# A change to a kernel

A Trainium2 kernel in raw Bass. Each change is traced through the code before it is run; then its result is given, and at the end why.

## The inputs

From the reference program:

~~~python
kernel_name = 'mk_lm_tower_d2_tok_ids1024_r4_724232'
~~~

The reference program's inputs, by name, type and shape:

~~~text
x: int32 [8, 256]
L0_tok_symbol_table: float32 [250, 256]
L0_tok_level_emb: float32 [4, 256]
L0_tok_prec_emb: float32 [7, 256]
L0_tok_scale_weights: float32 [5]
L0_tok_freq_adjust: float32 [128]
L0_tok_comb_weights: float32 [5]
L0_attn_w: float32 [256]
L0_attn_u: float32 [256]
L0_attn_mix_k: float32 [256]
L0_attn_mix_v: float32 [256]
L0_attn_mix_r: float32 [256]
L0_attn_Wk: float32 [256, 256]
L0_attn_Wv: float32 [256, 256]
L0_attn_Wr: float32 [256, 256]
L0_attn_Wo: float32 [256, 256]
L0_ffn_w1: float32 [1024, 256]
L0_ffn_conv_w: float32 [1024, 1, 3]
L0_ffn_conv_b: float32 [1024]
L0_ffn_w2: float32 [256, 1024]
L1_attn_w_attn: float32 [256, 768]
L1_attn_b_attn: float32 [768]
L1_attn_w_proj: float32 [256, 256]
L1_attn_b_proj: float32 [256]
L1_ffn_clip_x: float32 [1]
L1_ffn_clip_down: float32 [1]
L1_ffn_w_gate: float32 [704, 256]
L1_ffn_w_up: float32 [704, 256]
L1_ffn_w_down: float32 [256, 704]
~~~

## The kernel

This version passes the check below. Parts that the changes do not touch are left out, as marked.

~~~python
from contextlib import ExitStack
import numpy as np
import concourse.bass as bass
from concourse import mybir
F32, BF16, I32 = mybir.dt.float32, mybir.dt.bfloat16, mybir.dt.int32
ALU, ACT, AX = mybir.AluOpType, mybir.ActivationFunctionType, mybir.AxisListType
P = 128
B, S, D = 8, 256, 256
TT = S // P
DC = D // P
V = 250
HID, HC = 1024, 8
# ... lines 13 to 30 left out
        self.eng, self.sem, self.base, self.n, self.total = eng, sem, 0, 0, 0
# ... lines 32 to 52 left out
def tower(nc, d, out):
    ctx = ExitStack()
    with ctx:
        def sb(name, shape, dt=F32):
            return ctx.enter_context(nc.sbuf_tensor(name, shape, dt))
        def sem(name):
            return ctx.enter_context(nc.semaphore(name))
# ... lines 60 to 100 left out
        h3 = sb("h3", [P, B * TT, D])
# ... lines 102 to 109 left out
        early = Arena(h3[:].rearrange("p a b -> p (a b)"))
# ... lines 111 to 200 left out
        clips = sb("clips", [P, 2])
# ... lines 202 to 204 left out
        TB = 512
# ... lines 206 to 209 left out
        outb = room.take([2, 4, D])
        xr = outb[:, 0]
        NTB = B * S // TB
# ... lines 213 to 216 left out
        ld_att = sem("ld_att")
# ... lines 218 to 237 left out
        a_xn = sem("a_xn")
        a_xT = sem("a_xT")
        a_xTs = sem("a_xTs")
        a_xd = sem("a_xd")
        a_mix = sem("a_mix")
        a_mixr = sem("a_mixr")
        a_k = sem("a_k")
        a_v = sem("a_v")
        a_r = sem("a_r")
        a_t = [sem(f"a_t{i}") for i in range(4)]
        a_e = [sem(f"a_e{i}") for i in range(5)]
        a_q = sem("a_q")
        a_n = sem("a_n")
        a_rw = sem("a_rw")
        a_o = sem("a_o")
        f_sum = sem("f_sum")
        f_mean = sem("f_mean")
        f_w = sem("f_w")
        f_var = sem("f_var")
        f_rstd = sem("f_rstd")
        f_xq = sem("f_xq")
        f_xqT = sem("f_xqT")
        f_xqTs = sem("f_xqTs")
        f_dqr = sem("f_dqr")
        f_hid = [sem(f"f_hid{i}") for i in range(4)]
        f_deq = sem("f_deq")
        f_taps = sem("f_taps")
        f_conv = sem("f_conv")
        f_silu = sem("f_silu")
        f_hs = sem("f_hs")
        f_hr = sem("f_hr")
        f_cmax = sem("f_cmax")
        f_cmaxT = sem("f_cmaxT")
        f_s2 = sem("f_s2")
        f_s2r = sem("f_s2r")
        f_hq = sem("f_hq")
        f_o = sem("f_o")
        f_h = sem("f_h")
        g_var = sem("g_var")
        g_rstd = sem("g_rstd")
        g_xn = sem("g_xn")
        g_pre = sem("g_pre")
        g_free = sem("g_free")
        g_sum = sem("g_sum")
        g_xT = sem("g_xT")
        g_xTs = sem("g_xTs")
        g_q = sem("g_q")
        g_k = sem("g_k")
        g_v = sem("g_v")
        g_qs = sem("g_qs")
        g_ks = sem("g_ks")
        g_vs = sem("g_vs")
        g_s = sem("g_s")
        g_z = sem("g_z")
        g_tau = sem("g_tau")
        g_p = sem("g_p")
        g_pT = sem("g_pT")
        g_pTs = sem("g_pTs")
        g_y = sem("g_y")
        g_ys = sem("g_ys")
        g_o = sem("g_o")
        g_h = sem("g_h")
        g_flag = sem("g_flag")
        newton_chain = sem("newton_chain")
        again_chain = sem("again_chain")
        w_q8 = sem("w_q8")
        w_q8T = sem("w_q8T")
        i_col = sem("i_col")
        i_row = sem("i_row")
        i_max = sem("i_max")
        i_all = sem("i_all")
        i_x = sem("i_x")
        i_xT = sem("i_xT")
        i_xTs = sem("i_xTs")
        i_g = sem("i_g")
        i_u = sem("i_u")
        i_sg = sem("i_sg")
        i_gu = sem("i_gu")
        j_g = sem("j_g")
        j_gq = sem("j_gq")
# ... lines 318 to 323 stand in the diff
        LD_SMALL, LD_TOK, LD_MIX, LD_TERN, LD_ATT, LD_LATE = (16 * n for n in (6, 7, 2, 4, 9, 2))
        @block.sync
        def _(sp):
            for dst, src in ((tok8[:], d["x"]), (iota[:], d["iota"]),
                             (small[:, 0:5], d["comb"].partition_broadcast(P)),
                             (small[:, 5:10], d["scale"].partition_broadcast(P)),
                             (freqs[:, 0, :], d["freq"].partition_broadcast(P)),
                             (freqs[:, 1, :], d["math_freq"].partition_broadcast(P))):
                sp.dma_start(dst, src).then_inc(ld_small, 16)
            for dst, src in ((prec[:], d["prec"]), (prec_sel[:], d["prec_sel"]),
                             (sym[:], d["sym"].rearrange("c p n -> p c n")),
                             (lev[:], d["lev"]), (pe, d["pe"]), (ident[:], d["ident"]),
                             (tok_bc, d["x"].rearrange("b s -> (b s)").partition_broadcast(P))):
                sp.dma_start(dst, src).then_inc(ld_tok, 16)
            for dst, src in ((cols[:], d["cols"]), (wkvr[:], d["wkvr"])):
                sp.dma_start(dst, src).then_inc(ld_mix, 16)
            sp.wait_ge(lvl_done, 1)
            for j in range(4):
                sp.dma_start(lv_row[j:j + 1, :], lv8[:, 6, :]).then_inc(lvl_moved, 16)
            for dst, src in ((w1f[:], d["w1"]), (w2f[:], d["w2"]), (mask32, d["mask"]), (conv[:], d["conv"])):
                sp.dma_start(dst, src).then_inc(ld_tern, 16)
            for dst, src in ((wqk[:], d["wqk"]), (wv[:], d["wv"]), (bqk[:], d["bqk"]),
                             (v_bias[:], d["v_bias"].partition_broadcast(P)),
                             (wproj[:], d["wproj"]), (b_proj[:], d["b_proj"].partition_broadcast(P)),
                             (inv_k[:], d["inv_k"]), (wdf[:], d["wd"]),
                             (clips[:], d["clips"].partition_broadcast(P))):
                sp.dma_start(dst, src).then_inc(ld_att, 16)
            sp.wait_ge(f_h, B)
            for k in range(2):
# ... lines 353 to 359 stand in the diff
        @block.gpsimd
        def _(pool):
            pool.memset(neg_half[:], -0.5).then_inc(ones_set, 1)
            pool.wait_ge(ones_set, 1)
            for k in range(1, 5):
                pool.wait_ge(pe_scaled, k + 1)
                if k >= 2:
                    pool.wait_ge(pe_chain, k - 1)
                pool.tensor_tensor(pe[:, 0], pe[:, 0], pe[:, k], ALU.add).then_inc(pe_chain, 1)
            def mixer_rsqrt(b):
                pool.wait_ge(a_var, b + 1)
                pool.tensor_tensor(rstd[:], veps[:], neg_half[:], ALU.pow).then_inc(a_rstd, 1)
            def ternary_rsqrt(b):
                pool.wait_ge(f_var, b + 1)
                pool.tensor_tensor(rstd_f[:], veps_f[:], neg_half[:], ALU.pow).then_inc(f_rstd, 1)
            def mixer_receptance(b):
                pool.wait_ge(a_xd, b + 1)
                pool.tensor_tensor(xm[:, 2], xd[:], cols[:, 4, :].unsqueeze(2).broadcast_to([P, DC, S]), ALU.mult)\
                    .then_inc(pool_chain, 1)
                pool.wait_ge(pool_chain, 2 * b + 1)
                pool.tensor_tensor(xm[:, 2], xm[:, 2], xT[:, :, 0:S], ALU.add).then_inc(a_mixr, 1)
            def mixer_denominator(b):
                pool.wait_ge(a_q, b + 1)
                pool.wait_ge(a_e[2], b + 1)
                pool.tensor_tensor(no[:], e3[:], q_s[:, :, 0:S], ALU.mult).then_inc(pool_chain, 1)
                pool.wait_ge(a_e[3], b + 1)
                pool.wait_ge(pool_chain, 2 * b + 2)
                pool.tensor_tensor(no[:], no[:], e4[:], ALU.add).then_inc(a_n, 1)
            mixer_rsqrt(0)
            mixer_receptance(0)
            mixer_denominator(0)
            ternary_rsqrt(0)
            mixer_rsqrt(1)
            with pool.Fori(0, B - 2) as b:
                mixer_receptance(b + 1)
                mixer_denominator(b + 1)
                ternary_rsqrt(b + 1)
                mixer_rsqrt(b + 2)
            mixer_receptance(B - 1)
            mixer_denominator(B - 1)
            ternary_rsqrt(B - 1)
            def attention(first):
                def rsqrt(n):
                    pool.wait_ge(g_var, n)
                    pool.tensor_tensor(rstd[:], veps[:], neg_half[:], ALU.pow).then_inc(g_rstd, 1)
                def residual(b, i):
                    pool.wait_ge(g_q, i + 1)
                    pool.tensor_tensor(h3[:, bass.ds(b * TT, TT), :], h[:, bass.ds(b * TT, TT), :],
                                       b_proj[:].unsqueeze(1).broadcast_to([P, TT, D]), ALU.add)\
                        .then_inc(g_pre, 1)
                def row_sums(i):
                    pool.wait_ge(g_ys, i * QC + QC)
                    pool.tensor_tensor(ysum, ysum, yT, ALU.add).then_inc(g_sum, 1)
                rsqrt(2 * first + 1)
                rsqrt(2 * first + 2)
                residual(0, first)
                with pool.Fori(0, B - 2) as b:
                    rsqrt(2 * b + (2 * first + 3))
                    residual(b + 1, b + (first + 1))
                    row_sums(b + first)
                    rsqrt(2 * b + (2 * first + 4))
                residual(B - 1, first + B - 1)
                row_sums(first + B - 2)
                rsqrt(2 * first + 2 * B - 1)
                row_sums(first + B - 1)
                rsqrt(2 * first + 2 * B)
            attention(0)
            pool.wait_ge(g_flag, 1)
# ... lines 428 to 434 stand in the diff
        @block.scalar
        def _(act):
            act.wait_ge(sm_in, 1)
            act.activation(small[:, 0:10], small[:, 0:10], ACT.Exp).then_inc(sm_exp, 1)
            act.wait_ge(ld_mix, LD_MIX)
            act.activation(wneg[:], cols[:, 0, :], ACT.Exp).then_inc(wexp, 1)
            act.wait_ge(arg_ready, 1)
            act.activation(rnd, arg, ACT.Sin).then_inc(sin_done, 1)
            act.wait_ge(sm_ready, 1)
            for k in range(5):
                act.activation(pe[:, k], pe[:, k], ACT.Copy, scale=small[:, 5 + k:6 + k]).then_inc(pe_scaled, 1)
            def mixer_transposed(b):
                act.wait_ge(a_xT, b + 1)
                act.activation(xT[:, :, 1:S + 1], bank[1][:].rearrange("p (c s) -> p c s", c=DC),
                               ACT.Copy).then_inc(a_xTs, 1)
            def mixer_exponentials(b):
                for j, e in enumerate((e1, e2, e3, e4)):
                    act.wait_ge(a_t[j], b + 1)
                    act.activation(e[:], e[:], ACT.Exp).then_inc(a_e[j], 1)
                act.wait_ge(a_r, b + 1)
                act.activation(er[:], bank[3][:].rearrange("p (c s) -> p c s", c=DC), ACT.Exp,
                               scale=-1.0).then_inc(a_e[4], 1)
            def ternary_transposed(b):
                act.wait_ge(f_xqT, b + 1)
                act.activation(xqT[:], bank[7][:, 0:S].bitcast(BF16).rearrange("p (c s) -> p c s", c=DC),
                               ACT.Copy).then_inc(f_xqTs, 1)
                act.activation(dq_row[:], bank[7][:, S:2 * S], ACT.Copy).then_inc(f_dqr, 1)
            def silu(b):
                for m in range(HC):
                    if m % 2 == 0:
                        act.wait_ge(f_conv, b * 4 + (m // 2 + 1))
                    ins = act.activation(cv[:, m, :], bank[4 + m // 2][:, (m % 2) * S:(m % 2 + 1) * S], ACT.Silu,
                                         bias=conv[:, m, 3:4])
                ins.then_inc(f_silu, 1)
            def hidden_round(b):
                act.wait_ge(f_hs, b + 1)
                act.activation(cv[:], cv[:], ACT.Identity, bias=iota[:, 4:5]).then_inc(f_hr, 1)
            mixer_transposed(0)
            mixer_exponentials(0)
            for m in range(HC):
                for k in range(3):
                    ins = act.activation(taps[:, m, k, :], ident[:], ACT.Copy, scale=conv[:, m, k:k + 1])
            ins.then_inc(f_taps, 1)
            ternary_transposed(0)
            mixer_transposed(1)
            with act.Fori(0, B - 2) as b:
                mixer_exponentials(b + 1)
                silu(b)
                hidden_round(b)
                ternary_transposed(b + 1)
                mixer_transposed(b + 2)
            mixer_exponentials(B - 1)
# ... lines 487 to 492 stand in the diff
                   .then_inc(g_xTs, 1)
                for first, ready, dst, scale, done in ((0, g_q, qT, ATTN_SCALE, g_qs), (2, g_k, kT_s, 1.0, g_ks)):
                    act.wait_ge(ready, i + 1)
                    for m in range(QC):
                        ins = act.activation(dst[:, m, :], bank[first + m // 2][:, (m % 2) * S:(m % 2 + 1) * S],
                                             ACT.Identity, bias=bqk[:, first // 2, m:m + 1], scale=scale)
                    ins.then_inc(done, 1)
            def scores(i, n):
                act.wait_ge(g_s, i * H + (n + 1))
                act.activation(z[:, n, :], bank[2 + n % 2][:, 0:3 * P], ACT.Copy).then_inc(g_z, 1)
            def weigh(i, n):
                act.wait_ge(g_tau, i * len(GROUPS) + (1 if n < GROUPS[0][1] else 2))
                if n >= 4:
                    act.wait_ge(g_pT, i * H + (n - 3))
                for t, lo, hi in ((0, 0, P), (1, P, 3 * P)):
                    ins = act.activation(weights[:, n % 4, lo:hi], z[:, n, lo:hi], ACT.Relu,
                                         bias=ntau[:, 2 * n + t:2 * n + t + 1])
                ins.then_inc(g_p, 1)
            def transposed(i, n):
                act.wait_ge(g_pT, i * H + (n + 1))
                act.activation(PT[:, n % 4, :], bank[n % 2][:, 0:3 * P], ACT.Copy).then_inc(g_pTs, 1)
            def outputs(i, m):
                if m == 0:
                    act.wait_ge(g_free, i + 1)
                    act.wait_ge(g_sum, i + 1)
                act.wait_ge(g_y, i * QC + (m + 1))
                act.activation(yT[:, m, :], bank[5 + m % 2][:, 0:S], ACT.Copy).then_inc(g_ys, 1)
            def heads(i, j):
                if j is not None:
                    weigh(j, 0)
                    weigh(j, 1)
                for n in range(H):
                    if j is not None:
                        if n + 2 < H:
                            weigh(j, n + 2)
                        transposed(j, n)
                        if n % 4 == 2 and n > 4:
                            outputs(j, n // 4 - 1)
                    if i is not None:
                        scores(i, n)
                if j is not None:
                    outputs(j, QC - 1)
            def attention(first):
                if first == 0:
                    queries_keys(0)
                    silu(B - 1)
                    hidden_round(B - 1)
                else:
                    queries_keys(first)
                heads(first, None)
                with act.Fori(0, B - 1) as b:
                    queries_keys(b + (first + 1))
                    heads(b + (first + 1), b + first)
                heads(None, first + B - 1)
            attention(0)
            act.wait_ge(g_flag, 1)
# ... lines 549 to 555 stand in the diff
                    if m >= 3:
                        act.wait_ge(i_gu, tb * FC + (m - 2))
                    act.activation(sg[:, m % 3, :], bank[GATE_BANKS[m % 3]][:], ACT.Silu, scale=gusx[:, 0, m:m + 1])\
                       .then_inc(i_sg, 1)
            for tb in range(NTB):
                act.wait_ge(j_g, tb + 1)
                if tb >= 2:
                    act.wait_ge(j_o, tb - 1)
                act.activation(gq[:, tb % 2], gated[:, :, tb * TB:(tb + 1) * TB], ACT.Identity,
                               bias=iota[:, 3:4]).then_inc(j_gq, 1)
        @block.tensor
        def _(pe_):
            pe_.wait_ge(ld_tok, LD_TOK)
            for c, n in enumerate((P, V - P)):
                mm = pe_.matmul(bank[0][0:n, c * D:(c + 1) * D], prec_sel[:, c * P:c * P + n], prec[:],
                                start=True, stop=True)
            mm.then_inc(prec_mm, 1)
            pe_.wait_ge(tab_ready, 1)
            def embedding(b):
                pe_.wait_ge(a_onehot, b + 1)
                for t in range(TT):
                    n = 0
                    for c, k in enumerate((P, V - P, 4)):
                        for part in range(3):
                            if c < 2:
                                lhs = onehot[0:k, c, t * P:(t + 1) * P]
                            else:
                                lhs = oh_lv[0:k, bass.ds(b * S + t * P, P)]
                            mm = pe_.matmul(bank[1][:, t * D:(t + 1) * D], lhs, tab[0:k, c, part, :],
                                            start=(n == 0), stop=(n == 8))
                            n += 1
                mm.then_inc(a_emb, 1)
            def mixer_transposes(b):
                pe_.wait_ge(a_xn, b + 1)
                for t in range(TT):
                    for c in range(DC):
                        mm = pe_.transpose(bank[1][:, c * S + t * P:c * S + (t + 1) * P],
                                           xn[:, t, c * P:(c + 1) * P], ident[:])
                mm.then_inc(a_xT, 1)
            def mixer_projections(b):
                pe_.wait_ge(a_mix, b + 1)
                for j, done in ((0, a_k), (1, a_v), (2, a_r)):
                    if j == 2:
                        pe_.wait_ge(a_mixr, b + 1)
                    for m in range(DC):
                        for c in range(DC):
                            mm = pe_.matmul(bank[1 + j][:, m * S:(m + 1) * S],
                                            wkvr[:, j, c, m * P:(m + 1) * P], xm[:, j, c, :],
                                            start=(c == 0), stop=(c == DC - 1))
                    mm.then_inc(done, 1)
            def mixer_output(b):
                pe_.wait_ge(a_rw, b + 1)
                for t in range(TT):
                    for c in range(DC):
                        mm = pe_.matmul(bank[0][:, t * D:(t + 1) * D], rw[:, c, t * P:(t + 1) * P],
                                        wkvr[:, 3, c, :], start=(c == 0), stop=(c == DC - 1))
                mm.then_inc(a_o, 1)
            def ternary_transposes(b):
                pe_.wait_ge(f_xq, b + 1)
                xqT_ps = bank[7][:, 0:S].bitcast(BF16)
                for t in range(TT):
                    for c in range(DC):
                        pe_.transpose(xqT_ps[:, c * S + t * P:c * S + (t + 1) * P],
                                      xq[:, t, c * P:(c + 1) * P], ident16[:])
                for t in range(TT):
                    mm = pe_.transpose(bank[7][:, S + t * P:S + (t + 1) * P],
                                       dq[:, t:t + 1].broadcast_to([P, P]), ident[:])
                mm.then_inc(f_xqT, 1)
            def hidden(b):
                pe_.wait_ge(f_xqTs, b + 1)
                pe_.wait_ge(f_dqr, b + 1)
                for m in range(HC):
                    for c in range(DC):
                        mm = pe_.matmul(bank[4 + m // 2][:, (m % 2) * S:(m % 2 + 1) * S],
                                        w1q[:, c, m * P:(m + 1) * P], xqT[:, c, :],
                                        start=(c == 0), stop=(c == DC - 1))
                    if m % 2:
                        mm.then_inc(f_hid[m // 2], 1)
            def convolution(b):
                for m in range(HC):
# ... lines 636 to 672 left out
            def side_by_side(b, last):
# ... lines 674 to 679 left out
                if not last:
# ... lines 681 to 683 left out
                if not last:
# ... lines 685 to 831 left out
            def gate_up_block(tb, last):
                gate_up(tb, 0)
                for m in range(1, FC):
                    if m == 2 and not last:
# ... lines 836 to 838 left out
            with pe_.Fori(0, NTB - 1) as tb:
                gate_up_block(tb, False)
            gate_up_block(NTB - 1, True)
            turn(2)
            for tb in range(NTB):
# ... lines 844 to 851 left out
        def _(dve):
# ... lines 853 to 1078 left out
            def ternary_residual(b):
                dve.wait_ge(f_o, b + 1)
                for t in range(TT):
                    ht = h[:, bass.ds(b * TT + t, 1), :]
                    last = dve.scalar_tensor_tensor(ht, bank[0][:, t * D:(t + 1) * D], dq_h[:, t:t + 1], ht,
                                                    ALU.mult, ALU.add)
                last.then_inc(f_h, 1)
# ... lines 1086 to 1111 left out
            def side_by_side(b, last):
# ... lines 1113 to 1117 left out
                if not last:
# ... lines 1119 to 1125 left out
                if not last:
# ... lines 1127 to 1129 left out
                if not last:
# ... lines 1131 to 1138 left out
            dve.wait_ge(ld_att, LD_ATT)
# ... lines 1140 to 1210 left out
            def residual_beside(c, b, i, n, k):
                hb = h3[:, bass.ds(b * TT, TT), :]
# ... lines 1213 to 1216 left out
                elif k == 8:
                    dve.memset(wait_scratch[:, 10:11], 0.0).then_inc(g_free, 1)
                    for t in range(TT):
                        c.inc(dve.bn_stats(stats[:, t, :], h3[:, bass.ds(b * TT + t, 1), :]))
# ... lines 1221 to 1225 left out
                elif k == 16:
                    dve.wait_ge(g_rstd, n)
                    for t in range(TT):
                        ins = dve.tensor_scalar(xn4[:, bass.ds(b * TT + t, 1), :],
                                                h3[:, bass.ds(b * TT + t, 1), :], mv[:, t, 0:1],
# ... lines 1231 to 1303 left out
            def residual(c, b, i, n):
                dve.wait_ge(g_pre, i + 1)
                dve.wait_ge(g_o, i + 1)
                hb = h3[:, bass.ds(b * TT, TT), :]
# ... lines 1308 to 1311 left out
                c.inc(norm(c, h3, lambda t: xn4[:, bass.ds(b * TT + t, 1), :], b, n))
# ... lines 1313 to 1315 left out
            def int8_weights():
# ... lines 1317 to 1320 left out
                for scale, inverse in ((gus[:], guinv[:]), (ds[:, 0, :], ds[:, 1, :])):
                    step(dve.tensor_scalar(scale, scale, 1e-30, 1.0 / 127.0, ALU.max, ALU.mult))
                    step(dve.reciprocal(inverse, scale))
# ... lines 1324 to 1386 left out
            dve.tensor_tensor(glob[:, 3:4], glob[:, 0:1], iota[:, 2:3], ALU.mult).then_inc(i_col, 1)
            dve.wait_ge(i_row, 1)
            step(dve.tensor_reduce(glob[0:1, 1:2], bank[7][0:1, 0:P], AX.X, ALU.max))
            dve.tensor_scalar(flag[:], glob[0:1, 1:2], B + SUM_TOL, None, ALU.is_gt).then_inc(g_flag, 1)
            dve.wait_ge(g_flag, 1)
            redo = dve.value_load(flag[0:1, 0:1], min_val=0, max_val=1)
            again = Chain(dve, again_chain)
            with dve.If(redo > 0):
                attention(again, B, True)
            dve.wait_ge(clip_exp, 1)
            dve.wait_ge(g_h, B)
            step(dve.tensor_scalar(clips[:], clips[:], 1.0, None, ALU.add))
            step(dve.reciprocal(clips[:], clips[:]))
            step(dve.tensor_scalar(clips[:], clips[:], 1.0 / 127.0, None, ALU.mult))
            def everywhere(n, src):
                step(dve.tensor_reduce(glob[:, 0:1], src, AX.X, ALU.max))
                dve.tensor_copy(glob[:, 3:4], glob[:, 0:1]).then_inc(i_col, 1)
                dve.wait_ge(i_row, n + 1)
                dve.tensor_reduce(glob[0:1, 1:2], bank[7][0:1, 0:P], AX.X, ALU.max).then_inc(i_max, 1)
                dve.wait_ge(i_all, n)
                step(dve.tensor_copy(glob[:, 2:3], bank[7][:, P:P + 1]))
            everywhere(1, amax4[:, 0:B])
            step(dve.tensor_tensor(glob[:, 4:5], glob[:, 2:3], clips[:, 0:1], ALU.mult))
            step(dve.reciprocal(glob[:, 5:6], glob[:, 4:5]))
            step(dve.tensor_scalar(gusx[:], gus[:], glob[:, 4:5], None, ALU.mult))
            def int8_activations(c, tb):
                c.step(dve.tensor_scalar(xr, xn4[:, bass.ds(tb * 4, 4), :], glob[:, 5:6], 127.0, ALU.mult, ALU.min))
                dve.tensor_scalar(xr, xr, -128.0, MAGIC, ALU.max, ALU.add).then_inc(i_x, 1)
            def keep_transposed(tb):
                dve.wait_ge(i_xT, tb + 1)
                for m in range(DC):
                    ins = dve.tensor_scalar(xq4T[:, m, :], bank[m][:], MAGIC, None, ALU.subtract)
                ins.then_inc(i_xTs, 1)
            def gate(tb):
                for m in range(FC):
                    dve.wait_ge(i_u, tb * FC + (m + 1))
                    dve.wait_ge(i_sg, tb * FC + (m + 1))
                    dve.scalar_tensor_tensor(gated[:, m, bass.ds(tb * TB, TB)], bank[UP_BANKS[m % 3]][:],
                                             gusx[:, 1, m:m + 1], sg[:, m % 3, :], ALU.mult, ALU.mult)\
                       .then_inc(i_gu, 1)
            def gated_maximum(c, tb):
                dve.wait_ge(i_gu, tb * FC + FC)
                c.inc(dve.tensor_reduce(amax4[:, bass.ds(tb, 1)], gated[:, :, bass.ds(tb * TB, TB)], AX.XY,
                                        ALU.max, apply_absolute_value=True))
            int8_activations(c, 0)
            keep_transposed(0)
            int8_activations(c, 1)
            PER_I = 2
            with dve.Fori(0, NTB - 2) as tb:
                c.enter(tb, PER_I, NTB - 2)
                gate(tb)
                keep_transposed(tb + 1)
                gated_maximum(c, tb)
                int8_activations(c, tb + 2)
                c.leave()
            gate(NTB - 2)
            keep_transposed(NTB - 1)
            gated_maximum(c, NTB - 2)
            gate(NTB - 1)
            gated_maximum(c, NTB - 1)
            sync()
            everywhere(2, amax4[:, 0:NTB])
            step(dve.tensor_tensor(glob[:, 6:7], glob[:, 2:3], clips[:, 1:2], ALU.mult))
            step(dve.reciprocal(glob[:, 7:8], glob[:, 6:7]))
            step(dve.tensor_scalar(ds_row[:], ds_row[:], glob[:, 6:7], None, ALU.mult))
            def unload(tb):
                dve.wait_ge(j_o, tb + 1)
                if tb >= 2:
                    dve.wait_ge(stored[tb % 2], 16 * (tb // 2))
                ob = outb[:, tb % 2]
                for k in range(2):
                    ins = dve.tensor_tensor(ob[:, 2 * k:2 * k + 2, :],
                                            bank[2 * tb + k][:].rearrange("p (t n) -> p t n", t=2),
                                            ds_row[:].unsqueeze(1).broadcast_to([P, 2, D]), ALU.mult)
                ins.then_inc(j_m, 1)
            for tb in range(NTB):
                gt = gated[:, :, tb * TB:(tb + 1) * TB]
                step(dve.tensor_scalar(gt, gt, glob[:, 7:8], 127.0, ALU.mult, ALU.min))
                dve.tensor_scalar(gt, gt, -128.0, MAGIC, ALU.max, ALU.add).then_inc(j_g, 1)
                if tb >= 2:
# ... lines 1467 to 1472 stand in the diff
    pos = np.arange(S, dtype=np.float32)
    scales = np.array([1.0, 2.0, 4.0, 8.0, 16.0], np.float32)
    div = np.exp(np.arange(0, D, 2, dtype=np.float32) * np.float32(-np.log(10000.0) / D)).astype(np.float32)
    a = ((pos[None, :, None] / scales[:, None, None]).astype(np.float32) * div).astype(np.float32)
    pe = np.stack([np.sin(a), np.cos(a)], -1).reshape(5, S, D).astype(np.float32)
    half = D // 2
    base = (np.float32(1.0) / np.float32(10000.0) ** (np.arange(half, dtype=np.float32) / np.float32(half)))
    ids = {42: 5, 47: 5, 94: 6, 43: 3, 45: 3, 60: 2, 62: 2, 61: 1, 40: 0, 41: 0, 44: 0, 46: 0}
    sel = np.zeros((7, V), np.float32)
    for tok, i in ids.items():
        sel[i, tok] = 1.0
    iota = np.zeros((P, 8), np.float32)
    iota[:, 0] = np.arange(P)
    iota[:, 1] = np.arange(P) + P
    iota[HD::SLOT, 2] = 1.0
    iota[:, 3] = -MAGIC
    iota[:, 4] = MAGIC
    inv_k = np.zeros((P, 2, 8), np.float32)
    inv_k[:, 0] = 1.0 / (CH * np.arange(1, 9))
    inv_k[:, 1, 1:] = 1.0
    m = np.where(np.arange(P)[None, :] > np.arange(P)[:, None], np.float32(NEG), np.float32(0))
    return {
        "pe": np.ascontiguousarray(pe.reshape(5, TT, P, D).transpose(2, 0, 1, 3)),
        "math_freq": (base * np.float32(1.25)).astype(np.float32),
        "prec_sel": sel, "inv_k": inv_k, "iota": iota, "ident": np.eye(P, dtype=np.float32),
        "mask": m,
    }
def _padded(a, axis, n=SLOT):
    a = np.moveaxis(a, axis, -1)
    out = np.zeros(a.shape[:-1] + (H, n), a.dtype)
    out[..., :HD] = a.reshape(a.shape[:-1] + (H, HD))
    return np.moveaxis(out.reshape(a.shape[:-1] + (H * n,)), -1, axis)
def _layout_late(i):
    w, bias = i["L1_attn_w_attn"], i["L1_attn_b_attn"]
    parts = [_padded(w[:, k * D:(k + 1) * D], 1) for k in range(2)]
    bq, bk = (_padded(bias[k * D:(k + 1) * D], 0) for k in range(2))
    rows = lambda a: np.concatenate([a, np.zeros((FC * P - FF,) + a.shape[1:], a.dtype)], 0)
    down = i["L1_ffn_w_down"]
    return {
        "wqk": np.stack([_chunks(a) for a in parts], 1), "wv": _chunks(np.ascontiguousarray(w[:, 2 * D:])),
        "bqk": np.stack([b.reshape(QC, P).T for b in (bq, bk)], 1),
        "v_bias": bias[2 * D:], "wproj": _chunks(_padded(i["L1_attn_w_proj"], 0)), "b_proj": i["L1_attn_b_proj"],
        "wgu": np.stack([_chunks(rows(i["L1_ffn_" + n])) for n in ("w_gate", "w_up")], 1),
        "wd": _chunks(np.concatenate([down, np.zeros((D, FC * P - FF), down.dtype)], 1)),
        "clips": np.concatenate([i["L1_ffn_clip_x"], i["L1_ffn_clip_down"]]),
    }
def _layout(i):
    sym = np.zeros((2, P, D), np.float32)
    sym.reshape(2 * P, D)[:V] = i["L0_tok_symbol_table"]
    cols = np.stack([i["L0_attn_" + n].reshape(DC, P).T for n in ("w", "u", "mix_k", "mix_v", "mix_r")], 1)
    wkvr = np.stack([_chunks(np.ascontiguousarray(i["L0_attn_" + n].T)) for n in ("Wk", "Wv", "Wr", "Wo")], 1)
    return {
        "x": i["x"], "comb": i["L0_tok_comb_weights"], "scale": i["L0_tok_scale_weights"],
        "freq": i["L0_tok_freq_adjust"], "sym": sym, "lev": i["L0_tok_level_emb"], "prec": i["L0_tok_prec_emb"],
        "cols": cols, "wkvr": wkvr,
        **_layout_late(i),
        "w1": _chunks(np.ascontiguousarray(i["L0_ffn_w1"].T)),
        "w2": _chunks(np.ascontiguousarray(i["L0_ffn_w2"].T)),
        "conv": _chunks(np.concatenate([i["L0_ffn_conv_w"][:, 0, :], i["L0_ffn_conv_b"][:, None]], 1)),
    }
def kernel(**inputs):
    import concourse.bacc as _bacc
    from concourse.bass_utils import run_bass_kernel_spmd as _run
    host = {k: np.asarray(v) for k, v in inputs.items()}
    nc = _bacc.Bacc("TRN2", target_bir_lowering=False, num_devices=1)
    arrays, d = {}, {}
    for name, a in {**_layout(host), **_constants()}.items():
        a = np.ascontiguousarray(a)
        arrays[f"in_{name}"] = a
        d[name] = nc.dram_tensor(f"in_{name}", a.shape, mybir.dt.from_np(a.dtype), kind="ExternalInput").ap()
    out = nc.dram_tensor("out_0", (B, S, D), F32, kind="ExternalOutput").ap()
    tower(nc, d, out)
    r = _run(nc, [arrays], core_ids=[0])
    return r.results[0]["out_0"]
~~~

## The check

Each version is built for the chip and then run in the instruction-level simulator with its race detector on. The run must end, and the outputs must be finite and agree with the reference within bounds. A version can fail by a data race, a semaphore race, a deadlock, NaN or inf, wrong values, a read of memory that it has not written, or a refusal by the build. The simulator fills memory that was never written with NaN and refuses most reads of bytes that still belong to an earlier tile.

## Change 1, to the kernel above

~~~diff
--- before.py
+++ after.py
@@ -318,6 +318,7 @@
         j_m = sem("j_m")
         j_o = sem("j_o")
         j_out = sem("j_out")
+        j_last = sem("j_last")
         clip_exp = sem("clip_exp")
         stored = [sem("stored_even"), sem("stored_odd")]
         block = ctx.enter_context(nc.Block())
@@ -353,7 +354,10 @@
                 sp.dma_start(wguf[k], d["wgu"][:, k]).then_inc(ld_late, 16)
             out_v = out.rearrange("b (t p) n -> p (b t) n", p=P)
             for tb in range(NTB):
-                sp.wait_ge(j_out, tb + 1)
+                if tb < NTB - 1:
+                    sp.wait_ge(j_out, tb + 1)
+                else:
+                    sp.wait_ge(j_last, 1)
                 sp.dma_start(out_v[:, 4 * tb:4 * tb + 4, :], outb[:, tb % 2]).then_inc(stored[tb % 2], 16)
             for half in stored:
                 sp.wait_ge(half, 16 * (NTB // 2))
@@ -428,7 +432,7 @@
             redo = pool.value_load(flag[0:1, 0:1], min_val=0, max_val=1)
             with pool.If(redo > 0):
                 attention(B)
-            for tb in range(NTB):
+            for tb in range(NTB - 1):
                 pool.wait_ge(j_m, tb + 1)
                 pool.tensor_tensor(outb[:, tb % 2], outb[:, tb % 2], h3[:, 4 * tb:4 * tb + 4, :], ALU.add)\
                     .then_inc(j_out, 1)
@@ -487,6 +491,8 @@
             silu(B - 2)
             hidden_round(B - 2)
             ternary_transposed(B - 1)
+            act.wait_ge(ld_att, LD_ATT)
+            act.activation(clips[:], clips[:], ACT.Exp, scale=-1.0).then_inc(clip_exp, 1)
             def queries_keys(i):
                 act.wait_ge(g_xT, i + 1)
                 act.activation(xTg[:], bank[2][:].rearrange("p (c s) -> p c s", c=DC), ACT.Copy)\
@@ -549,7 +555,6 @@
             redo = act.value_load(flag[0:1, 0:1], min_val=0, max_val=1)
             with act.If(redo > 0):
                 attention(B)
-            act.activation(clips[:], clips[:], ACT.Exp, scale=-1.0).then_inc(clip_exp, 1)
             with act.Fori(0, NTB) as tb:
                 for m in range(FC):
                     act.wait_ge(i_g, tb * FC + (m + 1))
@@ -1467,6 +1472,9 @@
                     unload(tb - 2)
             unload(NTB - 2)
             unload(NTB - 1)
+            dve.wait_ge(j_m, NTB)
+            last = outb[:, (NTB - 1) % 2]
+            dve.tensor_tensor(last, last, h3[:, 4 * (NTB - 1):4 * NTB, :], ALU.add).then_inc(j_last, 1)
 def _chunks(a, n=P):
     return np.ascontiguousarray(a.reshape(-1, n, a.shape[-1]).transpose(1, 0, 2))
 def _constants():
~~~

### Trace

1. The diff, in order.
 - Semaphores: a new `j_last`.
 - SP: the last store waits `j_last >= 1` instead of `j_out >= NTB`. NTB = 8*256/512 = 4.
 - Pool: the final add loop runs tb = 0..2 instead of 0..3.
 - ACT: the `clips` Exp moves from after the redo branch to after `ternary_transposed(B - 1)`, with a new `ld_att` wait.
 - DVE: after `unload(3)`, a wait `j_m >= 4`, then an add of `h3[:, 12:16]` into `outb[:, 1]`, incrementing `j_last`.

2. `j_last` counting. One increment by DVE, one wait by SP for 1, no clear. `j_out` now reaches 3, and SP waits 1, 2, 3. No other printed line waits on `j_out`; `unload` waits on `stored`. One more semaphore is allocated. The printed list from `a_xn` to `stored` holds about 125 names, and more are in left-out lines. The Trainium skill gives 256 per core, of which some are reserved, so one more is unlikely to overflow.

3. Slot reuse of `outb[:, 1]`. tb=1: unload(1) writes, j_m=2, Pool adds, j_out=2, SP stores, stored_odd=16. tb=3: `dve.wait_ge(stored[1], 16*(3//2))` = 16, so unload(3) overwrites only after the first odd store completes. It issues two tensor_tensors, k=0 and k=1, and only k=1 increments `j_m`.

4. Does the DVE add read completed writes? `j_m >= 4` is signalled by k=1 of unload(3). k=0 precedes it on the same engine. The Trainium skill says VectorE's queue is strict FIFO and increments fire on completion; the next op starts after the pipe drains, so k=0 is finished when k=1 completes. Pool formerly relied on the same single increment to read both halves. `j_m` rises only on DVE, one per unload, so 4 means all four unloads. The read-after-write closes.

5. Does DVE's read of `h3[:, 12:16]` see final data? h3 is written by Pool `residual` (`g_pre`) and by DVE in the residual lines, then normed into xn4 by DVE. Before the tail DVE waited `g_h >= B`, and `int8_activations` consumed xn4 derived from h3. On the redo path Pool writes h3 again, and DVE's attention waits `g_pre`. DVE's own last h3 write comes before the `unload` instructions whose increments `dve.wait_ge(j_m, NTB)` waits for. Nothing printed writes h3 after. `early` aliases h3 but serves early work. Closed.

6. Shapes and ports. `last` is [P, 4, D] and `h3[:, 12:16, :]` is [P, 4, 256], both F32 SBUF starting at partition 0; legal on VectorE. The name `last` inside the dve body: `ternary_residual` assigns its own local, so no closure is rebound. The `last` parameters of `side_by_side` and others are local too.

7. Store order. SP waits `j_last` 1, then stores `outb[:, 1]`. Pool's tb=2 touches `outb[:, 0]` only, independent of DVE's slot 1. The final waits are stored_even 32, stored_odd 32: two stores each. No cycle: unload(3) needs store 1, which needs Pool tb=1.

8. The moved Exp: who writes `clips`? SP's ninth ld_att transfer, after `lvl_done`, with no wait on anything ACT does later; LD_ATT = 16*9 = 144 with nine DMAs. ACT's wait for 144 therefore covers the data. SP's later `f_h >= B` comes after these issues, so no deadlock arises.

9. Does an ld_att destination share memory that ACT or others still use in the mixer phase? The DMA issue is unmoved, so that hazard is unchanged. `clips` is its own `sb` tensor, not an arena view. Is the DMA issue gated on late DVE progress? Only `lvl_done`, needed before the embedding.

10. Readers of `clips`. DVE waits `clip_exp >= 1`, then adds 1 in place: the sequence 1+exp(-x), reciprocal, /127. The Exp still runs once, outside Fori and If. Does DVE touch `clips` earlier? The printed lines show none before that wait. `int8_weights` works on gus and ds.

11. Neighbours on ACT. The Exp stands between `ternary_transposed(B - 1)` and `attention(0)`, whose first acts wait on `g_xT`. Could stalling ACT on `ld_att` block something the DMAs need? They need only SP and `lvl_done`, which DVE raises without waiting on ACT, so no. DVE itself waits `ld_att` too before attention. The table set switches, which costs time only. Sine, Silu and Exp keep their functions.

12. Removed block: the old Exp carried no wait of its own; ACT now goes from the If to the Fori, which waits `i_g`. Those waits remain. ACT's old position relied on indirect order for the DMA; the new place waits directly.

13. Weighing: no fault found. The riskiest access is the DVE in-place add on `outb[:, 1]`, closed by `dve.wait_ge(j_m, NTB)` together with `stored[1] >= 16`. Residual risk lies in left-out lines touching h3. The forecast is a pass.

Verdict before the run: it passes the check (chance of passing: 90 in 100).

### Result

The version passed the check.

## Why change 1 passed

A near version failed with a semaphore race:

~~~text
SemaphoreRace: DVE (I-6783) increments semaphore 217:j_out from 3 to 4 and is not ordered after SP (I-93)'s wait for it >= 3, which can be met by Pool (I-305) (incremented it to 3) and also by this update: on hardware the wait may pass after either.
~~~

From that version to this one:

~~~diff
--- before.py
+++ after.py
@@ -319,4 +319,5 @@
         j_o = sem("j_o")
         j_out = sem("j_out")
+        j_last = sem("j_last")
         clip_exp = sem("clip_exp")
         stored = [sem("stored_even"), sem("stored_odd")]
@@ -354,5 +355,8 @@
             out_v = out.rearrange("b (t p) n -> p (b t) n", p=P)
             for tb in range(NTB):
-                sp.wait_ge(j_out, tb + 1)
+                if tb < NTB - 1:
+                    sp.wait_ge(j_out, tb + 1)
+                else:
+                    sp.wait_ge(j_last, 1)
                 sp.dma_start(out_v[:, 4 * tb:4 * tb + 4, :], outb[:, tb % 2]).then_inc(stored[tb % 2], 16)
             for half in stored:
@@ -1471,5 +1475,5 @@
             dve.wait_ge(j_m, NTB)
             last = outb[:, (NTB - 1) % 2]
-            dve.tensor_tensor(last, last, h3[:, 4 * (NTB - 1):4 * NTB, :], ALU.add).then_inc(j_out, 1)
+            dve.tensor_tensor(last, last, h3[:, 4 * (NTB - 1):4 * NTB, :], ALU.add).then_inc(j_last, 1)
 def _chunks(a, n=P):
     return np.ascontiguousarray(a.reshape(-1, n, a.shape[-1]).transpose(1, 0, 2))
~~~

The easiest place to break is the last handover to SP, because the final add now runs on DVE while Pool still does the first three.

DVE reaches its add after `dve.wait_ge(j_m, NTB)`, and `j_m` is raised only by DVE's own `unload`. Nothing makes DVE wait for Pool's add of tb=2, so the two adds may finish in either order. Sharing `j_out` would make SP's wait for 3 ambiguous. Pool's tb=2 increment is meant to satisfy it, but a DVE increment arriving first also would, and SP could then store `outb[:, 0]` before Pool's add had landed.

The near version's message names exactly this. DVE raises `j_out` from 3 to 4, not ordered after SP's wait for `>= 3`, which Pool or DVE can meet.

Here DVE increments `j_last` and SP's last trip waits `sp.wait_ge(j_last, 1)`. Pool alone raises `j_out`, to 3, and DVE alone raises `j_last`, to 1. The rule, that a wait must not be satisfiable by another engine's increment that is ordered neither after the wait nor after the increments the wait counts, fits the message.

Slot 1 is safe to rewrite because `unload(3)` waits `stored[1] >= 16`. The moved Exp is covered by `act.wait_ge(ld_att, LD_ATT)`, 144 for nine DMAs. A chip run was not run.

The trace in hindsight. The forecast was right. Step 2 decided it: one increment and one wait on `j_last`, and `j_out` reaching 3 for waits 1, 2, 3. It did not spell out that DVE is unordered with Pool's tb=2 add, which is why a separate semaphore is needed.

False in step 2: "about 125 names". The printed semaphores from `a_xn` to `stored` are 96, 97 with `j_last`.

False in step 4: "the next op starts after the pipe drains, so k=0 is finished". The Trainium skill says an op that is not held starts earlier and that DRAIN is no visibility fence. What orders the add is the wait on `j_m`.

Step 5 rested on left-out DVE lines for the `h3` writes. The pass settles the semaphore-count doubt for the build.

To carry over. When one trip of a producer loop moves to another engine, check whether its increment can satisfy a wait meant for the old engine's earlier trip; if that increment is ordered neither after the wait nor after the increments the wait counts, the moved trip needs its own semaphore or such an ordering.
